# A change to a kernel

A Trainium2 kernel in raw Bass. Each change is traced through the code before it is run; then its result is given, and at the end why.

## The inputs

From the reference program:

~~~python
kernel_name = 'mk_perceiver_d1_seqx_r2_ac9f15'
~~~

The reference program's inputs, by name, type and shape:

~~~text
x: float32 [1, 256, 2048]
ctx_4096: float32 [1, 25088, 2048]
L0_attn_Wq: float32 [2048, 64, 32]
L0_attn_bq: float32 [64, 32]
L0_attn_Wk: float32 [2048, 64, 8]
L0_attn_bk: float32 [64, 8]
L0_attn_Wv: float32 [2048, 64, 8]
L0_attn_bv: float32 [64, 8]
L0_ffn_W_base: float32 [2048, 2048]
L0_ffn_b_base: float32 [2048]
L0_ffn_W_gate: float32 [8, 2048]
L0_ffn_A: float32 [8, 16, 2048]
L0_ffn_B: float32 [8, 2048, 16]
~~~

## The kernel

This version passes the check below. Parts that the changes do not touch are left out, as marked.

~~~python
from contextlib import ExitStack
import concourse.bass as bass
from concourse import mybir
F32 = mybir.dt.float32
U32 = mybir.dt.uint32
ALU = mybir.AluOpType
ACT = mybir.ActivationFunctionType
AX = mybir.AxisListType
F32R = mybir.dt.float32r
BF16 = mybir.dt.bfloat16
P = 128
BANK = 512
# ... lines 13 to 23 left out
def perceiver_block(nc, x, ctx, wq, bq, wk, bk, wv, bv, w_base, b_base, w_gate, lora_a, lora_b, out):
    _, TOK, DIM = x.shape
# ... lines 26 to 29 left out
    EXPERTS, RANK, _ = lora_a.shape
    OUTF = w_base.shape[0]
    TT = TOK // P
    DC = DIM // P
    KB = 512
# ... lines 35 to 38 left out
    ER = EXPERTS * RANK
    AG = ER + EXPERTS
    SCALE = 1.0 / float(DH) ** 0.5
    FB = OUTF // KB
    OCT = P // 8
    SQ = 32
    QR = P // SQ
    QF = DIM // QR
    RG = KB // SQ
    HALF = QF // 2
    CH = DC // 2
# ... lines 50 to 84 left out
    with ExitStack() as stack:
# ... lines 86 to 121 left out
        win = put(at_probs + 12 * KIB, "win", [P, P // SQ, DIM // QR])
# ... lines 123 to 126 left out
        b_nat = put(at_b, "b_nat", [P, DC, ER])
        quads = put(at_b, "quads", [P, TT, QR, P])
# ... lines 129 to 139 left out
        iota8 = sb("iota8", [P, EXPERTS])
# ... lines 141 to 201 left out
        gate_e = late("gate_e", [P, TT, EXPERTS])
        gate_s = late("gate_s", [P, TT])
        gate_r = late("gate_r", [P, TT])
        gate_p = late("gate_p", [P, TT, EXPERTS])
# ... lines 206 to 210 left out
        pick = late("pick", [P, TT, 2, EXPERTS])
        route = late("route", [P, TT, EXPERTS])
# ... lines 213 to 223 left out
        lg = late("lg", [P, TT, EXPERTS])
# ... lines 225 to 234 left out
        x_loaded = [[sem(f"x_loaded{t}_{half}") for half in range(2)] for t in range(TT)]
# ... lines 236 to 264 left out
        probs_moved = [sem(f"probs_moved{q}") for q in range(TT)]
# ... lines 266 to 269 left out
        acc_updated = sem("acc_updated")
# ... lines 271 to 290 left out
        b_loaded = sem("b_loaded")
# ... lines 292 to 294 left out
        att_shifted = sem("att_shifted")
        att_exped = sem("att_exped")
        att_out = sem("att_out")
        att_recip = sem("att_recip")
        att_normed = sem("att_normed")
        att_back = sem("att_back")
        a_summed = sem("a_summed")
        base_first = sem("base_first")
        base_kept = [sem(f"base_kept{t}") for t in range(TT)]
        o_kept = sem("o_kept")
        oc_ready = sem("oc_ready")
        router_kept = sem("router_kept")
        x1b_ready = sem("x1b_ready")
        x1_summed = sem("x1_summed")
        router_done = sem("router_done")
        gate_max = sem("gate_max")
        gate_exped = sem("gate_exped")
        hw_ready = sem("hw_ready")
        hwt_done = sem("hwt_done")
        hwt_ready = sem("hwt_ready")
        base_done = sem("base_done")
        y_ready = sem("y_ready")
        stored = sem("stored")
        x_dram = x[0].rearrange("(t p) d -> p t d", p=P)
        out_dram = out[0].rearrange("(t p) d -> p t d", p=P)
        wk_rows = wk.rearrange("(a c i) d h -> a i c (d h)", a=QR, i=SQ)
        wv_rows = wv.rearrange("(a c i) d h -> a i c (d h)", a=QR, i=SQ)
        wq_rows = wq_dram.rearrange("(a c i) n -> a i c n", a=QR, i=SQ)
        def w_hi(w):
            return (more_hi if w >= MORE_W and w // RING_CH % 2 else ch_hi)[:, w % RING_CH, :]
        def w_lo(w):
            return (more_lo if w >= MORE_W and w // RING_CH % 2 else ch_lo)[:, w % RING_CH, :]
        class Turn:
            def __init__(self, i, step, off=0):
                self.i, self.step, self.off, self.parity = i, step, off, (1 + step) % 2
                self.first = isinstance(i, int) and i < 0
# ... lines 331 to 337 stand in the diff
                return self.i * (2 * n) + n * (2 * self.off + 1 + self.step) + plus
        def x0_part(part, k):
            return part[:, k // TT * 4:k // TT * 4 + 4, k % TT * P:(k % TT + 1) * P]
        def piece_of(v, by_tiles):
            return (v % PIECES, v // PIECES) if by_tiles else (v // TT, v % TT)
        def out_bank(v, by_tiles):
            return END_BANKS[v] if by_tiles else OUT_BANK + v % 2
        FIRST = Turn(-1, 1)
        START = (Turn(0, 0), Turn(0, 1))
        PAIRS = (NB - 3) // 2
        WQ_PAIRS = DC // 2
        LAST_M = PAIRS - WQ_PAIRS
        assert LAST_M == OUTF // P - 1
        REST = (Turn(PAIRS, 0), Turn(PAIRS, 1))
        PIECE_AFTER = {6: 0, 8: 1, 9: 2, 11: 3, 13: 4, 15: 5}
        LATE_AFTER = {0: 6, 1: 7}
        SECOND_PIECE_AFTER = {7: 0, 8: 1, 9: 2, 11: 3, 13: 4, 15: 5}
        def in_pairs(eng, work):
            with eng.Fori(1, WQ_PAIRS) as i:
                for step in range(2):
                    work(Turn(i, step))
        def in_w_pairs(eng, work):
            with eng.Fori(0, PAIRS - WQ_PAIRS) as m:
                for step in range(2):
                    work(Turn(m, step, WQ_PAIRS), m)
        block = stack.enter_context(nc.Block())
        @block.sync
        def _(sp):
            def load_rows(j, src):
                sp.dma_start(raw[:, j % 2], src).then_inc(raw_loaded[j], 16)
            def ctx_rows(row0, j):
                return ctx[0, bass.ds(row0, KB), j * BANK:(j + 1) * BANK].rearrange("(t p) d -> p t d", p=P)
            def load_quarters(h, src, to=quart, done=quart_loaded):
                for a in range(QR):
                    sp.dma_start(to[a * SQ:(a + 1) * SQ, h], src(a)).then_inc(done[h], 16)
            def ctx_quarter(row0, h):
                return lambda a: ctx[0, bass.ds(row0, KB), a * QF + h * HALF:a * QF + (h + 1) * HALF].rearrange(
                    "(r j) x -> j r x", j=SQ)
            def load_in_chunks(to, src, a, done):
                sp.dma_start(to.rearrange("p (c a i) -> p a c i", a=QR, i=SQ)[:, a],
                             src[:, a * QF:(a + 1) * QF].rearrange("p (c i) -> p c i", i=SQ)).then_inc(done, 16)
            def load_win(m):
                for a in range(QR):
# ... lines 381 to 390 left out
            for t in range(TT):
                for half in range(2):
                    cols = slice(half * DIM // 2, (half + 1) * DIM // 2)
                    sp.dma_start(x_in[:, t, cols], x_dram[:, t, cols]).then_inc(x_loaded[t][half], 16)
# ... lines 395 to 397 left out
            for j in range(2):
                load_rows(j, ctx_rows(0, j))
            load_quarters(1, ctx_quarter(KB, 1))
            for j in range(2):
                sp.wait_ge(nat_ready[j], 1)
                load_rows(j + 2, ctx_rows(0, j + 2))
            def next_quarters(turn, h, src):
                sp.wait_ge(chunk_transposed, turn.times(DC, CH * (h + 1)))
                load_quarters(h, src)
            def move_next_probs(turn, q):
                sp.wait_ge(probs_ready, turn.times(TT, q + 1))
                for b in range(QR):
                    sp.dma_start(quads[b * SQ:(b + 1) * SQ, q], probs[:, q, b * P:(b + 1) * P]).then_inc(probs_moved[q], 16)
            def next_block(turn, m=None):
                step = turn.step if m is not None else None
                quarter = ctx_quarter
                next_quarters(turn, 0, quarter(turn.times(KB, KB), 0))
                if step == 1:
                    store_turned(m, 3)
                for j in range(2):
                    sp.wait_ge(nat_ready[j + 2], turn.times(1))
                    load_rows(j, ctx_rows(turn.times(KB), j))
                if step == 0:
                    store_turned(m, 0)
                if step == 1:
                    store_turned(m, 4)
                next_quarters(turn, 1, quarter(turn.times(KB, KB), 1))
                if step == 0:
                    store_turned(m, 1)
                for j in range(2):
                    if j == 1 and step == 1:
                        sp.wait_ge(wt_stored[4], m * 16 + 16)
                    sp.wait_ge(nat_ready[j], turn.times(1, 1))
                    load_rows(j + 2, ctx_rows(turn.times(KB), j + 2))
                    if j == 0 and step == 1:
                        sp.wait_ge(wt_stored[3], m * 16 + 16)
# ... lines 434 to 451 stand in the diff
            last_row0 = REST[1].times(KB)
            sp.wait_ge(chunk_transposed, DC * (NB - 1) + CH)
            store_turned(LAST_M, 3)
            for j in range(2):
                sp.wait_ge(nat_ready[j + 2], NB - 1)
# ... lines 457 to 464 stand in the diff
                             b_.rearrange("(a d) h -> a (d h)", a=1)).then_inc(bias_loaded, 16)
            load_w_rows(0, wk_rows)
            sp.wait_ge(nat_ready[0], NB)
            load_rows(2, ctx_rows(last_row0, 2))
            store_turned(LAST_M, 4)
            sp.wait_ge(nat_ready[1], NB)
            load_rows(3, ctx_rows(last_row0, 3))
            for k in range(5):
                sp.wait_ge(wt_stored[k], 16 * (LAST_M + 1))
            load_w_rows(1, wk_rows)
            for j in range(2, PIECES):
                sp.wait_ge(nat_ready[j], NB)
                load_w_rows(j, wk_rows)
            sp.dma_start(side_rows[32:32 + REP, 0:QKC],
                         bq.rearrange("d (g j) -> j (d g)", j=REP), allow_slow_non_contiguous=True).then_inc(bias_loaded, 16)
            for a in range(QR):
                load_in_chunks(side_rows[64:64 + EXPERTS, :], w_gate, a, gate_loaded)
            for n, rows in ((1, wq_rows), (2, wv_rows)):
                for j in range(PIECES):
                    sp.wait_ge(nat_ready[j], NB + n)
                    load_w_rows(j, rows)
            def store_qk(n, w, of):
                for t in range(TT):
                    sp.wait_ge(qk_split, TT * n + t + 1)
                    for at, slots in STACK_RUNS[w]:
                        sp.dma_start(qk_dram[w, t, at:at + slots.stop - slots.start].rearrange("s g m d -> m (s g) d"),
                                     of[:, t, slots].rearrange("p s (g d) -> p (s g) d", d=DH)).then_inc(qk_stored, 16)
            def heads_back(w, to):
                sp.wait_ge(qk_stored, 3 * TT * (2 - w) * 16)
                for m in range(0, P, SLICE):
                    for t in range(TT):
                        at = P // TT * t
                        sp.dma_start(to[at:at + STACK, m:m + SLICE],
                                     qk_dram[w, t, :, :, m:m + SLICE].rearrange("s g m d -> (s g) m d")).then_inc(qk_back, 16)
            store_qk(0, 1, k_nat)
            sp.wait_ge(nat_ready[0], NB + 3)
            for a in range(QR):
# ... lines 502 to 516 left out
        def _(pool):
            pool.memset(ident[:, :], 0.0).then_inc(consts_set, 1)
            pool.memset(ones[:, :], 1.0).then_inc(consts_set, 1)
            pool.iota(iota8[:, :], [[1, EXPERTS]], base=0, channel_multiplier=0,
# ... lines 521 to 527 left out
            for t in range(TT):
                pool.memset(acc[:, t, :], 0.0).then_inc(acc_updated, 1)
# ... lines 530 to 540 left out
            with pool.Fori(0, WQ_PAIRS) as i:
                for step in range(2):
                    pool.dma_start(wq_in[:], wq[bass.ds(i * (2 * P) + step * P, P)].rearrange("p d h -> p (d h)")
                                   ).then_inc(wq_loaded, 16)
                    split_block(Turn(i, step), range(2))
                    pool.wait_ge(wq_loaded, i * 32 + 16 * step + 16)
                    pool.tensor_tensor(w4[:, :, 0], w4[:, :, 0], w4[:, :, 1], ALU.add).then_inc(wq_half, 1)
                    pool.tensor_tensor(w4[:, :, 2], w4[:, :, 2], w4[:, :, 3], ALU.add).then_inc(wq_half, 1)
                    pool.wait_ge(wq_half, i * 4 + 2 * step + 2)
                    pool.tensor_tensor(wq_out[:], w4[:, :, 0], w4[:, :, 2], ALU.add).then_inc(wq_summed, 1)
                    pool.wait_ge(wq_summed, i * 2 + step + 1)
                    pool.dma_start(wq_dram[bass.ds(i * (2 * P) + step * P, P)], wq_out[:]).then_inc(wq_stored, 16)
                    pool.wait_ge(wq_stored, i * 32 + 16 * step + 16)
                    split_block(Turn(i, step), range(2, PIECES))
# ... lines 555 to 562 left out
            def w_pair(turn, m):
                if turn.step == 1:
# ... lines 565 to 594 left out
            def sums(src, out, rows, before):
                quads = src[rows].rearrange("p (n j) -> p n j", j=REP)
                first, second = half_sum[0][rows], half_sum[1][rows]
                pool.tensor_tensor(first, quads[:, :, 0], quads[:, :, 1], ALU.add).then_inc(a_summed, 1)
                pool.tensor_tensor(second, quads[:, :, 2], quads[:, :, 3], ALU.add).then_inc(a_summed, 1)
                pool.wait_ge(a_summed, before + 2)
                for c in range(PC):
                    cols = slice(c * P, (c + 1) * P)
                    to = out[rows, cols].rearrange("p (a b g) -> p b a g", a=QR, b=PC)
                    pool.tensor_tensor(to, first[:, cols].rearrange("p (b a g) -> p b a g", a=QR, b=PC),
                                       second[:, cols].rearrange("p (b a g) -> p b a g", a=QR, b=PC),
                                       ALU.add).then_inc(a_summed, 1)
                pool.wait_ge(a_summed, before + 2 + PC)
            pool.wait_ge(gate_loaded, 16 * QR)
            sums(side_rows, gate_sum, slice(64, 64 + EXPERTS), 0)
            pool.wait_ge(a_loaded, 16 * QR)
            sums(a_nat, a_sum, slice(0, P), 2 + PC)
# ... lines 612 to 620 left out
            def add_bias(piece):
                t, cols = piece // FB, slice(piece % FB * KB, (piece % FB + 1) * KB)
# ... lines 623 to 625 left out
                pool.tensor_tensor(x2_b[:, t, cols], acc[:, t, cols], b_base_all[:, cols], ALU.add).then_inc(x1b_ready, 1)
# ... lines 627 to 633 left out
        def _(act):
# ... lines 635 to 646 left out
            def hi_chunk(number, c):
                act.wait_ge(chunk_transposed, number + 1)
                if not isinstance(number, int) or number >= RING_CH:
# ... lines 650 to 659 left out
            def softmax(turn, q):
# ... lines 661 to 663 left out
                if turn.by_dma:
                    to = to.rearrange("p (b t j) -> p t b j", b=QR, t=KT)
                    of = of.rearrange("p (t b j) -> p t b j", b=QR, t=KT)
# ... lines 667 to 671 left out
            def probs_group(turn, q):
                if turn.by_dma:
# ... lines 674 to 677 left out
            def row_piece(turn, j):
                hi_piece(j, turn.times(16, 16), turn.times(8, 2 * j + 2 - 8), None if turn.first else out_ready)
            def late_row_piece(turn, j):
                hi_piece(j, turn.times(16), turn.times(8, 2 * j + 2 - 16), None if turn.second else out_ready)
# ... lines 682 to 684 left out
            def iteration(turn):
                late = {} if turn.first else {8: 2, 11: 3} if turn.second else {LEAD: 2, 7: 3}
                for c in range(LEAD, DC if turn.last else DC + LEAD):
                    hi_chunk(turn.times(DC, c), c)
                    if c == LEAD and not turn.first:
                        for q in range(TT):
                            softmax(turn, q)
                    if c == (7 if turn.second else 5) and not turn.first:
# ... lines 693 to 696 left out
                    rows = FIRST_ROWS if turn.first else SECOND_ROWS if turn.second else ROWS
# ... lines 698 to 779 left out
            def v_group(k):
                t, half = k // 2, k % 2
                act.wait_ge(plain_done, H_V + k + 1)
                for j in range(2):
                    rows, col = slice(DH * j, DH * (j + 1)), (KVH + 1) * j + 4 * half
# ... lines 785 to 795 left out
            for w in range(RING_CH, PRE_W + RING_CH):
# ... lines 797 to 801 left out
                if k == GATE_AFTER:
                    hi_group(G_GATE, G_GATE, ag_hi[:, :, ER:AG],
                             ps[:, MID_BANK + G_GATE % 2, 0:DC * EXPERTS].rearrange("p (c n) -> p c n", c=DC))
# ... lines 805 to 807 left out
                if k == GSUM_AFTER:
                    hi_group(G_GSUM, G_GSUM, sum_hi[:, :, ER:AG],
                             ps[:, MID_BANK + G_GSUM % 2, 0:PC * EXPERTS].rearrange("p (c n) -> p c n", c=PC))
# ... lines 811 to 834 left out
            for half in range(2):
                act.wait_ge(att_back, half + 1)
                for t in range(TT):
                    act.activation(o_nat[:, t].rearrange("p (d g) -> p g d", g=KVH)[:, 4 * half:4 * half + 4, :],
                                   ps[:, MID_BANK + half, :].rearrange("p (g t d) -> p t g d", g=4, t=TT)[:, t],
                                   ACT.Copy, accum_out=o_sum[:, t, half:half + 1]).then_inc(o_kept, 1)
# ... lines 841 to 859 left out
        def _(dve):
# ... lines 861 to 871 left out
            def lo_x_tile(g0, tile):
                for k in range(tile * X_GROUPS // TT, (tile + 1) * X_GROUPS // TT):
                    c, t = slice((k % 4) * 4, (k % 4) * 4 + 4), slice((k // 4) * P, (k // 4 + 1) * P)
# ... lines 875 to 885 left out
            def normalise(t, src, dst):
                to = dst[:, t, :].rearrange("p (c a i) -> p a c i", a=QR, i=SQ)
                from_ = src[:, t, :].rearrange("p (a c i) -> p a c i", a=QR, i=SQ)
# ... lines 889 to 897 left out
            factors(0, slice(0, TT), 1, ln_a, ln_b)
            for t in range(TT):
                normalise(t, x_in, x_hat0)
            def lo_x0(k):
                lo_group(G_X0 + k, x0_part(xt_lo, k), bank4(X0_BANKS[k % X_RING]), x0_part(xt_hi, k))
            for k in range(X_GROUPS - LEAD):
                lo_x0(k)
            def transpose_chunk(number, c, blocks):
                if not isinstance(number, int) or number >= RING_TR:
                    dve.wait_ge(chunk_split, number + 1 - RING_TR)
                zeroth = isinstance(number, int) and number < DC
                if c % CH == 0:
                    if zeroth:
                        dve.wait_ge(quart0_loaded[c // CH % 2], 16 * QR)
                    else:
                        dve.wait_ge(quart_loaded[c // CH % 2], blocks)
                src = (quart0 if zeroth else quart)[:, c // CH % 2].rearrange("p r (c i) -> p c r i", i=SQ)[:, c % CH]
                dve.transpose(tr[:, c % RING_TR, :].rearrange("p (r i) -> p r i", i=SQ), src).then_inc(chunk_transposed, 1)
            def lo_chunk(number, c):
                dve.wait_ge(chunk_hi, number + 1)
                dve.tensor_tensor(ch_lo[:, c % RING_CH, :], tr[:, c % RING_TR, :], ch_hi[:, c % RING_CH, :].bitcast(F32),
                                  ALU.subtract).then_inc(chunk_split, 1)
            for c in range(AHEAD):
                transpose_chunk(c, c, 0)
            for c in range(LEAD):
                lo_chunk(c, c)
                transpose_chunk(c + AHEAD, c + AHEAD, 0)
                lo_x0(X_GROUPS - LEAD + c)
            def maximum(turn, q):
                new, old = 1 - turn.parity, turn.parity
                if q == 0:
                    dve.wait_ge(max_ready, turn.times(TT))
                    dve.wait_ge(scores_ready, turn.times(1))
                else:
                    dve.wait_ge(chunk_used, turn.times(DC))
                dve.tensor_reduce(blk_max[:, q:q + 1], ps[:, SCORE_BANK + TT * new + q, :], AX.X, ALU.max,
                                  negate=True).then_inc(blkmax_ready, 1)
                dve.wait_ge(blkmax_ready, turn.times(TT, q + 1 - TT))
# ... lines 936 to 942 stand in the diff
                dve.wait_ge(denom_scaled, turn.times(1))
                dve.tensor_tensor(denom[:, :], denom_s[:, :], row_sum[:, :], ALU.add).then_inc(denom_ready, 1)
            def add_pieces(turn, vs):
                for v in vs:
                    dc, q = piece_of(v, turn.over)
                    piece = acc[:, q, dc * BANK:(dc + 1) * BANK]
                    dve.wait_ge(out_ready, turn.times(8, v + 1 - 8))
                    dve.scalar_tensor_tensor(piece, piece, alpha[:, 1 - turn.parity, q:q + 1],
                                             ps[:, out_bank(v, turn.over), :],
                                             ALU.mult, ALU.add).then_inc(acc_updated, 1)
            def add_late_piece(turn, v):
                dc, q = piece_of(v, False)
                piece = acc[:, q, dc * BANK:(dc + 1) * BANK]
                dve.wait_ge(out_ready, turn.times(8, v + 1 - 16))
# ... lines 957 to 963 stand in the diff
                src = probs[:, q].rearrange("p (t m) -> p t m", t=KT) if turn.by_dma else bank4(q)
                lo_group(turn.times(TT, G_PT + q - TT), pt_lo[:, q], src, pt_hi[:, q])
            ADD_AFTER = {10: 0, 12: 1, 13: 2, 15: 3, 17: 4}
            ADD_LATE_AFTER = {3: 5, 5: 6, 7: 7}
            def turn_win(m, k):
                if k == 0:
                    dve.wait_ge(win_loaded, m * 64 + 64)
                elif k < 4:
                    if k >= 2:
                        dve.wait_ge(wt_stored[k - 2], m * 16 + 16)
                else:
                    dve.wait_ge(win_summed, m + 1)
                if k < 4:
                    src, dst = win[:].rearrange("p r (c i) -> p c r i", i=SQ)[:, 4 * k:4 * k + 4], stages[k % 2]
                else:
                    src, dst = stage[:].rearrange("p (r c i) -> p c r i", r=4, i=SQ), stage2
                dve.transpose(dst[:].rearrange("p (c r j) -> p c r j", c=4, j=SQ), src).then_inc(win_turned, 1)
            def iteration(turn, m=None):
                lagging = not turn.first and not turn.second
                if not turn.first:
                    for q in range(TT):
                        maximum(turn, q)
                for c in range(LEAD, DC if turn.last else DC + LEAD):
                    lo_chunk(turn.times(DC, c), c)
                    if c in ADD_LATE_AFTER and lagging:
                        add_late_piece(turn, ADD_LATE_AFTER[c])
                    if c == (7 if turn.second else 5) and not turn.first:
                        if turn.by_dma:
                            for q in range(TT):
# ... lines 993 to 1003 stand in the diff
                        turn_win(m, TURN_AFTER[turn.step, c])
            iteration(FIRST)
            for turn in START:
                iteration(turn)
            in_pairs(dve, iteration)
            in_w_pairs(dve, iteration)
            for turn in REST:
                iteration(turn, LAST_M)
            for q in range(TT):
                maximum(end, q)
            add_pieces(REST[1], (4,))
            for v in (5, 6):
                add_late_piece(end, v)
            probs_group(end, 0)
            add_late_piece(end, 7)
            rescale(end)
            dve.wait_ge(denom_ready, NB + 1)
            link(dve.reciprocal(denom_s[:, :], denom[:, :]))
            link(dve.tensor_tensor(old_scale[:, :], alpha[:, 1 - end.parity, :], denom_s[:, :], ALU.mult))
            dve.wait_ge(x_again, 16)
            rescaled = {}
            def piece_at(v):
                dc, q = piece_of(v, True)
                return dc, q, slice(dc * BANK, (dc + 1) * BANK)
            def old_piece(v):
                dc, q, cols = piece_at(v)
                chain[0] += 1
                rescaled[v] = chain[0]
                dve.scalar_tensor_tensor(acc[:, q, cols], acc[:, q, cols], old_scale[:, q:q + 1], x_nat[:, q, cols],
                                         ALU.mult, ALU.add).then_inc(dve_step, 1)
            def finish_piece(v):
                dc, q, cols = piece_at(v)
                dve.wait_ge(dve_step, rescaled[v])
                dve.wait_ge(out_ready, end.times(8, v + 1 - 8))
                dve.scalar_tensor_tensor(acc[:, q, cols], ps[:, out_bank(v, True), :], denom_s[:, q:q + 1], acc[:, q, cols],
                                         ALU.mult, ALU.add).then_inc(acc_updated, 1)
                dve.wait_ge(acc_updated, 8 * (NB - 1) + 2 + v + 1)
                last = dve.bn_stats(stats[:, q, dc, :], acc[:, q, cols])
                if dc == PIECES - 1:
                    link(last)
            def normalise_half(t, half):
                to = x_nat[:, t, half * DIM // 2:(half + 1) * DIM // 2].rearrange("p (c a i) -> p a c i", a=QR, i=SQ)
                from_ = acc[:, t, :].rearrange("p (a c i) -> p a c i", a=QR, i=SQ)[:, :, half * CH:(half + 1) * CH]
# ... lines 1047 to 1059 left out
            factors(1, slice(0, 1), 0, ln_a, ln_b)
            for half in range(2):
                normalise_half(0, half)
# ... lines 1063 to 1072 left out
            factors(1, slice(1, 2), 1, ln_a, ln_b)
            for half in range(2):
                normalise_half(1, half)
# ... lines 1076 to 1131 left out
            for w in range(RING_CH, PRE_W + RING_CH):
# ... lines 1133 to 1138 left out
                if k == GATE_AFTER:
                    lo_group(G_GATE, ag_lo[:, :, ER:AG],
                             ps[:, MID_BANK + G_GATE % 2, 0:DC * EXPERTS].rearrange("p (c n) -> p c n", c=DC), ag_hi[:, :, ER:AG])
                if k == SUM_AFTER:
                    lo_group(G_SUM, sum_lo[:, :, 0:ER], bank4(MID_BANK + G_SUM % 2), sum_hi[:, :, 0:ER])
                if k == GSUM_AFTER:
                    lo_group(G_GSUM, sum_lo[:, :, ER:AG],
                             ps[:, MID_BANK + G_GSUM % 2, 0:PC * EXPERTS].rearrange("p (c n) -> p c n", c=PC), sum_hi[:, :, ER:AG])
# ... lines 1147 to 1178 left out
            for t in range(TT):
# ... lines 1180 to 1182 left out
                dve.tensor_scalar(oc_nat[:, t, :].rearrange("p (c a x) -> p a c x", c=PC, a=QR),
                                  o_nat[:, t, :].rearrange("p (a c x) -> p a c x", c=PC, a=QR),
# ... lines 1185 to 1208 left out
            factors(2, slice(0, TT), 1, ln3_a, ln3_b, of=var3)
# ... lines 1210 to 1221 left out
            link(dve.tensor_tensor(gate_p[:, :, :], gate_e[:, :, :],
                                   gate_r[:, :].unsqueeze(2).broadcast_to([P, TT, EXPERTS]), ALU.mult))
# ... lines 1224 to 1241 left out
            for t in range(TT):
                dve.tensor_tensor(hw[:, t, :].rearrange("p (e r) -> p e r", e=EXPERTS),
                                  router_u[:, t, 0:ER].rearrange("p (e r) -> p e r", e=EXPERTS),
                                  route[:, t, :].unsqueeze(2).broadcast_to([P, EXPERTS, RANK]),
# ... lines 1246 to 1251 left out
            def with_base(ob):
                for t in range(TT):
                    piece = slice(ob * KB, (ob + 1) * KB)
                    link(dve.scalar_tensor_tensor(x2_b[:, t, piece], base_x[:, t, piece], ln3_a[:, t:t + 1], x2_b[:, t, piece],
                                                  ALU.mult, ALU.add))
            def result(ob):
                for t in range(TT):
                    piece = slice(ob * KB, (ob + 1) * KB)
# ... lines 1260 to 1273 left out
        def _(pe):
# ... lines 1275 to 1279 left out
            def group(g, bank, ins, back=RING):
                if not isinstance(g, int) or g >= back:
# ... lines 1282 to 1285 left out
            def x_groups(n, g0, src, tiles=range(TT)):
                for k in [k for k in range(X_GROUPS) if k // 4 in tiles]:
                    if k % 2 == 0:
                        pe.wait_ge(xhat_ready, TT + k // 2 + 1)
                    if k % 4 == 0 or k == 6:
                        pe.wait_ge(acc_updated, 8 * (NB - 1) + 2 + PIECES + k // 3)
# ... lines 1292 to 1308 left out
            def chunk_scores(turn, c):
                if turn.first and c % 4 == 0:
                    pe.wait_ge(lo_drained, G_X0 + TT * (c // 4 + 1))
                pe.wait_ge(chunk_split, turn.times(DC, c + 1))
                for q in range(TT):
                    last = product(SCORE_BANK + TT * turn.parity + q, x_part(xt_hi, c, q), x_part(xt_lo, c, q),
                                   ch_hi[:, c % RING_CH, :], ch_lo[:, c % RING_CH, :], start=(c == 0), stop=(c == DC - 1))
                    if q == 0 and c == DC - 1:
                        last.then_inc(scores_ready, 1)
                last.then_inc(chunk_used, 1)
            def probs_group(turn, q):
                pe.wait_ge(probs_ready, turn.times(TT, q + 1 - TT))
                group(turn.times(TT, G_PT + q - TT), q, [probs[:, q, a * P:(a + 1) * P] for a in range(4)])
            def weighted_piece(turn, v):
                if turn.over and v in (0, PIECES - 1):
                    pe.wait_ge(lo_drained, turn.times(TT, G_PT - 1 + (v > 0)))
                elif turn.by_dma and v < TT:
                    pe.wait_ge(lo_drained, turn.times(TT, G_PT - 1 + v))
                elif v == 0:
                    pe.wait_ge(lo_drained, turn.times(TT, G_PT))
                dc, q = piece_of(v, turn.over)
                pe.wait_ge(nat_ready[dc], turn.times(1))
                if not turn.over or v < TT:
                    pe.wait_ge(acc_updated, turn.times(8, v + 1 - 8))
                for t in range(KT):
                    last = product(out_bank(v, turn.over), pt_hi[:, q, t, :], pt_lo[:, q, t, :],
                                   nat_hi[:, dc, t, :], nat_lo[:, dc, t, :], start=(t == 0), stop=(t == KT - 1))
                last.then_inc(out_ready, 1)
            def late_piece(turn, v):
                dc, q = piece_of(v, False)
                pe.wait_ge(nat_ready[dc], turn.times(1, -1))
                pe.wait_ge(acc_updated, turn.times(8, v + 1 - 16))
                for t in range(KT):
                    last = product(out_bank(v, False), pt_hi[:, q, t, :], pt_lo[:, q, t, :],
                                   nat_hi[:, dc, t, :], nat_lo[:, dc, t, :], start=(t == 0), stop=(t == KT - 1))
                last.then_inc(out_ready, 1)
            def iteration(turn):
                lagging = not turn.first and not turn.second
                for c in range(DC):
# ... lines 1348 to 1354 stand in the diff
                    if c in pieces and not turn.first:
                        weighted_piece(turn, pieces[c])
            iteration(FIRST)
            for turn in START:
                iteration(turn)
            in_pairs(pe, iteration)
            in_w_pairs(pe, lambda turn, m: iteration(turn))
            for turn in REST:
                iteration(turn)
            end = Turn(NB // 2, 0)
            for q in range(TT):
                late_piece(end, 6 + q)
                probs_group(end, q)
            for v in range(TT * PIECES):
                weighted_piece(end, v)
                if v == PIECES + 1:
                    x_groups(1, G_X1, x_nat, tiles=(0,))
            bias = (side_rows[0:1, 0:QKC], side_rows[32:32 + REP, 0:QKC], side_rows[0:1, QKC:2 * QKC])
            bias_ones = (ones[0:1, :], ones[32:32 + REP, :], ones[0:1, :])
            def projection(n, c, t):
                last = product(QKV_BANKS[n] + t, x_part(xt_hi, c, t), x_part(xt_lo, c, t),
                               nat_hi[:, c // 4, c % 4, :], nat_lo[:, c // 4, c % 4, :],
                               start=False, stop=(c == DC - 1))
                if c == DC - 1:
                    last.then_inc(qkv_done, 1)
                elif c % 4 == 3 and t == TT - 1:
                    last.then_inc(w_used, 1)
            def projection_bias(n, t):
                pe.matmul(ps[:, QKV_BANKS[n] + t, :], bias_ones[n], bias[n], start=True, stop=False)
            pe.wait_ge(bias_loaded, 3 * 16)
            pe.wait_ge(acc_updated, 8 * (NB - 1) + 2 + PIECES)
            for t in range(TT):
                pe.wait_ge(lo_drained, G_X1 + X_GROUPS // TT * t + (1 if t else PIECES))
                projection_bias(0, t)
                for c in range(DC):
                    if c % 4 == 0:
                        pe.wait_ge(nat_ready[c // 4], NB + 1)
                        pe.wait_ge(lo_drained, G_X1 + X_GROUPS // TT * t + c // 4 + 1)
                    projection(0, c, t)
                    if t == 0 and c == DC - 1:
                        x_groups(1, G_X1, x_nat, tiles=(1,))
            for n in (1, 2):
                if n == 1:
                    pe.wait_ge(acc_updated, 8 * NB + 2)
                if n == 2:
                    pe.wait_ge(qk_rested, TT)
                for t in range(TT):
                    projection_bias(n, t)
                for c in range(DC):
                    if c % 4 == 0:
                        pe.wait_ge(nat_ready[c // 4], NB + n + 1)
                    for t in range(TT):
                        projection(n, c, t)
            def split_done(w):
                if by_pool(w):
                    pe.wait_ge(pool_split, pool_splits(w))
                else:
                    pe.wait_ge(chunk_split, dve_splits(w))
            def base_chunk(w):
                ob, c = w // DC, w % DC
                split_done(w)
                for t in range(TT):
                    if c == 0 and ob:
                        pe.wait_ge(base_kept[t], ob)
                    last = product(t, x_part(xt_hi, c, t), x_part(xt_lo, c, t),
                                   w_hi(w), w_lo(w), start=(c == 0), stop=(c == DC - 1))
                    if c == DC - 1 and t == 0:
# ... lines 1422 to 1429 stand in the diff
                                         start=True, stop=True)
                last.then_inc(att_scores, 1)
            def chunk_cols(src, c):
                return src[:, c * P:(c + 1) * P]
            def gate_group(g, src, count):
                pe.wait_ge(lo_drained, g - 1)
                for c in range(count):
                    last = pe.transpose(ps[:, MID_BANK + g % 2, c * EXPERTS:(c + 1) * EXPERTS],
                                        chunk_cols(src[64:64 + EXPERTS], c),
                                        ident[64:64 + EXPERTS, 64:64 + EXPERTS])
                last.then_inc(group_done, 1)
            for w in range(PRE_W):
                base_chunk(w)
                if w in A_AFTER:
                    if 0 in A_AFTER[w]:
                        pe.wait_ge(a_loaded, 16 * QR)
                        pe.wait_ge(qk_rested, 2 * TT)
                    for g in A_AFTER[w]:
                        group(G_A + g, MID_BANK + (G_A + g) % 2, [chunk_cols(a_nat, 4 * g + a) for a in range(4)])
                if w == GATE_AFTER:
                    pe.wait_ge(gate_loaded, 16 * QR)
                    gate_group(G_GATE, side_rows, DC)
                if w == SUM_AFTER:
                    pe.wait_ge(a_summed, 2 * (2 + PC))
                    group(G_SUM, MID_BANK + G_SUM % 2, [chunk_cols(a_sum, a) for a in range(PC)])
                if w == GSUM_AFTER:
                    gate_group(G_GSUM, gate_sum, PC)
                if w in V_AFTER:
                    if 0 in V_AFTER[w]:
                        for t in range(TT):
                            pe.wait_ge(v_copied[t], 2)
                    for k in V_AFTER[w]:
                        t, half = k // 2, k % 2
                        plain_group(H_V + k, [v_dup[:, t, 4 * half + a].rearrange("p r e -> p (r e)") for a in range(4)])
                if w == PRE_W - 2:
                    pe.wait_ge(qk_back, 16 * 2 * TT * (P // SLICE))
                    pe.wait_ge(lo_drained, G_GSUM + 1)
                    pair_scores(0)
            pair_scores(1)
            def rows_out(oo):
                pe.wait_ge(plain_drained, h_att(oo) + 1)
                if oo == 8:
                    pe.wait_ge(att_normed, 2)
                for mm in range(4):
                    col = (oo % 8 // 2 * 4 + mm) * 2 * (KVH + 1)
                    for t in range(TT):
                        last = pe.matmul(ps[64 * t:64 * t + DH, OUT_BANK + oo % 2, col:col + 2 * (KVH + 1)],
                                         att_t[:, oo % 4, mm, 64 * t:64 * t + DH], v_t[:, t, 4 * oo + mm, :],
                                         start=True, stop=True)
                last.then_inc(att_out, 1)
            def router_chunks(first, end_):
                for c in range(first, end_):
                    for t in range(TT):
                        if c == 0:
                            pe.wait_ge(base_kept[t], FB)
                        last = product(t, x_part(xt_hi, c, t), x_part(xt_lo, c, t), ag_hi[:, c, :], ag_lo[:, c, :],
                                       start=(c == 0), stop=(c == DC - 1))
                    if c == DC - 1:
                        last.then_inc(router_done, 1)
            for o in range(OCT + 2):
                if 2 <= o < OCT:
                    pe.wait_ge(att_shifted, o - 1)
                    pair_scores(o)
                if 1 <= o <= OCT:
# ... lines 1494 to 1500 stand in the diff
                    rows_out(o - 2)
                if o < OCT:
                    for w in range(W_AT[o], W_AT[o + 1]):
                        base_chunk(w)
                if o == OCT:
                    router_chunks(0, 4)
            router_chunks(4, 8)
            pe.wait_ge(att_normed, 4)
            for g in range(KVH):
                last = pe.transpose(ps[:, MID_BANK + g // 4, (g % 4) * P:(g % 4 + 1) * P], o_norm[:, g, :], ident[:, :])
                if g % 4 == 3:
                    last.then_inc(att_back, 1)
            router_chunks(8, 14)
            pe.wait_ge(plain_drained, h_att(OCT - 1) + 1)
            for t in range(TT):
                pe.wait_ge(oc_ready, t + 1)
                group(G_OC + t, PLAIN_BANK + t, [chunk_cols(oc_nat[:, t], c) for c in range(PC)], back=t + 1)
            router_chunks(14, DC)
            for t in range(TT):
                pe.wait_ge(lo_drained, G_OC + t + 1)
                if t == 0:
                    pe.wait_ge(o_kept, 2 * TT)
                for c in range(PC):
                    last = product(MID_BANK + t, x_part(oc_hi, c, t), x_part(oc_lo, c, t), sum_hi[:, c, :], sum_lo[:, c, :],
                                   start=(c == 0), stop=(c == PC - 1))
                last.then_inc(router_done, 1)
            def sum_chunks(ob):
                for c in range(PC):
                    w = BASE_W + PC * ob + c
                    split_done(w)
                    for t in range(TT):
                        last = product(SUM_BANKS[ob] + t, x_part(oc_hi, c, t), x_part(oc_lo, c, t),
                                       w_hi(w), w_lo(w), start=(c == 0))
                    last.then_inc(chunk_used, 1)
            def experts_out(ob):
                for t in range(TT):
# ... lines 1537 to 1553 left out
STACK_RUNS = (((0, slice(0, 3)), (3, slice(0, 2)), (5, slice(0, 1))), ((0, slice(0, 3)), (3, slice(1, 3)), (5, slice(2, 3))))
# ... lines 1555 to 1582 left out
~~~

## The check

Each version is built for the chip and then run in the instruction-level simulator with its race detector on. The run must end, and the outputs must be finite and agree with the reference within bounds. A version can fail by a data race, a semaphore race, a deadlock, NaN or inf, wrong values, a read of memory that it has not written, or a refusal by the build. The simulator fills memory that was never written with NaN and refuses most reads of bytes that still belong to an earlier tile.

## Change 1, to the kernel above

~~~diff
--- before.py
+++ after.py
@@ -331,7 +331,7 @@
                 self.last = isinstance(i, int) and 2 * i + 1 + step == NB - 1
                 self.over = isinstance(i, int) and 2 * i + 1 + step == NB
                 self.second = isinstance(i, int) and 2 * i + 1 + step == 1
-                self.by_dma = not (self.first or self.second or self.over)
+                self.by_dma = not (isinstance(i, int) and 2 * i + 1 + step <= 2 or self.over)
             def times(self, n, plus=0):
                 if isinstance(self.i, int):
                     return n * (2 * self.i + 1 + self.step) + plus
@@ -434,18 +434,22 @@
                         load_win(m + 1)
                 if step == 0:
                     store_turned(m, 2)
-                for q in range(TT):
-                    move_next_probs(turn, q)
+                if not (turn.first or turn.second):
+                    for q in range(TT):
+                        move_next_probs(turn, q)
             for turn in START:
                 next_block(turn)
             in_pairs(sp, next_block)
             sp.wait_ge(wq_stored, 16 * DC)
             load_win(0)
             in_w_pairs(sp, next_block)
-            def load_expert(e):
-                sp.dma_start(b_nat[:, :, e * RANK:(e + 1) * RANK],
-                             lora_b[e].rearrange("(o p) r -> p o r", p=P)).then_inc(b_loaded, 16)
+            def load_experts(half):
+                cols = slice(half * CH, (half + 1) * CH)
+                for e in range(EXPERTS):
+                    sp.dma_start(b_nat[:, cols, e * RANK:(e + 1) * RANK],
+                                 lora_b[e].rearrange("(o p) r -> p o r", p=P)[:, cols]).then_inc(b_loaded, 16)
             next_block(REST[0], LAST_M)
+            load_experts(1)
             def load_w_rows(j, src):
                 for a in range(QR):
                     sp.dma_start(w_rows[j][a * SQ:(a + 1) * SQ], src[a][:, 4 * j:4 * j + 4, :]).then_inc(w_rows_loaded[j], 16)
@@ -457,8 +461,7 @@
                 load_rows(j, ctx_rows(last_row0, j))
             sp.dma_start(x_nat[:], x_dram).then_inc(x_again, 16)
             sp.wait_ge(lo_drained, G_PT + TT * (NB - 1))
-            for e in range(EXPERTS):
-                load_expert(e)
+            load_experts(0)
             sp.wait_ge(chunk_transposed, DC * NB)
             for col, b_ in enumerate((bk, bv)):
                 sp.dma_start(side_rows[0:1, col * QKC:(col + 1) * QKC],
@@ -936,7 +939,6 @@
                 dve.tensor_tensor(neg_max[:, new, q:q + 1], neg_max[:, old, q:q + 1],
                                   blk_max[:, q:q + 1], ALU.min).then_inc(max_ready, 1)
             def rescale(turn):
-                dve.wait_ge(acc_updated, turn.times(8, 2 - 8))
                 dve.wait_ge(denom_ready, turn.times(1))
                 dve.wait_ge(alpha_ready, turn.times(TT))
                 dve.tensor_tensor(denom_s[:, :], denom[:, :], alpha[:, 1 - turn.parity, :], ALU.mult).then_inc(denom_scaled, 1)
@@ -957,7 +959,7 @@
                 dve.scalar_tensor_tensor(piece, piece, alpha[:, turn.parity, q:q + 1], ps[:, out_bank(v, False), :],
                                          ALU.mult, ALU.add).then_inc(acc_updated, 1)
             def turn_probs(turn, q):
-                dve.wait_ge(probs_moved[q], turn.times(16 * QR, -16 * QR))
+                dve.wait_ge(probs_moved[q], turn.times(16 * QR, -2 * 16 * QR))
                 dve.transpose(probs[:, q].rearrange("p (t i a) -> p t a i", t=KT, a=QR),
                               quads[:, q].rearrange("p a (t j) -> p t a j", t=KT)).then_inc(group_done, 1)
             def probs_group(turn, q):
@@ -993,11 +995,10 @@
                                 turn_probs(turn, q)
                         for q in range(TT):
                             probs_group(turn, q)
+                        rescale(turn)
                     n = c + AHEAD
                     if n < DC or not turn.last:
                         transpose_chunk(turn.times(DC, n), n, turn.times(16 * QR, 16 * QR * (n // DC)))
-                    if c == 7 and not turn.first:
-                        rescale(turn)
                     if c in ADD_AFTER and not turn.first:
                         add_pieces(turn, (ADD_AFTER[c],))
                     if m is not None and (turn.step, c) in TURN_AFTER:
@@ -1348,7 +1349,7 @@
                     chunk_scores(turn, c)
                     if c in LATE_AFTER and lagging:
                         late_piece(turn, LATE_AFTER[c])
-                    if c == 3 and turn.second:
+                    if c == (3 if turn.second else 1) and not (turn.first or turn.by_dma):
                         for q in range(TT):
                             probs_group(turn, q)
                     pieces = SECOND_PIECE_AFTER if turn.second else PIECE_AFTER
@@ -1422,8 +1423,8 @@
                         last.then_inc(base_first, 1)
                 last.then_inc(chunk_used, 1)
             def pair_scores(o):
-                for t in range(TT):
-                    for m in range(8 * o, 8 * o + 8):
+                for m in range(8 * o, 8 * o + 8):
+                    for t in range(TT):
                         at = slice(P // TT * t, P // TT * t + STACK)
                         last = pe.matmul(ps[64 * t:64 * t + DH, MID_BANK + o % 2, (m % 8) * DH:(m % 8 + 1) * DH],
                                          q_t[at, m, :], k_t[at, m, :],
@@ -1494,7 +1495,7 @@
                     pe.wait_ge(att_exped, o)
                     plain_group(h_att(o - 1), [att_e[:, (o - 1) % 2, a * P:(a + 1) * P] for a in range(4)])
                     if o == B_STEP:
-                        pe.wait_ge(b_loaded, 16 * EXPERTS)
+                        pe.wait_ge(b_loaded, 2 * 16 * EXPERTS)
                         for k in range(DC // 4):
                             plain_group(H_B + k, [b_nat[:, 4 * k + a, :] for a in range(4)])
                 if o >= 2:
~~~

### Trace

1. The diff, hunk by hunk.
 - `by_dma` becomes false for the int turn numbered 2 (number = `2*i+1+step`). It touches `probs`, PSUM banks 0 and 1, and `group_done`.
 - `next_block` skips `move_next_probs` for the first and second turns (`quads`, `probs_moved`).
 - `load_expert` becomes `load_experts(half)`. Half 1 is issued right after `next_block(REST[0], LAST_M)`, half 0 at the old place (`b_nat`, `b_loaded`).
 - `rescale` loses its `acc_updated` wait.
 - `turn_probs` waits for 64 fewer on `probs_moved`.
 - DVE's `rescale` moves from c == 7 to just after `probs_group` (c == 7 in the second turn, else 5).
 - PE's `probs_group` runs at c == 3 in turn 1 and c == 1 in turn 2.
 - `pair_scores` swaps its loops.
 - The `b_loaded` threshold doubles.

2. Which turns move probs? `FIRST` is number 0, `START` is 1 and 2, and Fori turns are symbolic, so their `by_dma` stays true. `REST` is NB-2 and NB-1; `end` is NB, which is `over`. `move_next_probs(turn, q)` waits `probs_ready >= TT*n + q + 1`, and softmax of turn n yields `TT*(n-1)+q+1`, so block n moves the probs of turn n+1. Skipping n = 1 drops the move for turn 2. Block 2 moves for turn 3, and `REST[0]` moves for NB-1. `turn_probs` now waits 64n-128: 64 at turn 3, 128 at turn 4, 64(NB-3) at NB-1. Moves complete for turns 3 to n number n-2, each giving 64. The counts agree.

3. Turn 2 on PE. At c = 0, `late_piece(turn, 6)`; at c = 1, `late_piece(turn, 7)` and then the two groups, waiting `probs_ready >= TT+q+1` = 3 and 4. Can this lock up? The late piece 7 waits `acc_updated >= 16+8-16 = 8`: two memsets and six adds, the sixth being `ADD_LATE_AFTER[3]` on DVE, a wait that stood at this place before. The softmax on ACT comes at c == LEAD and needs `maximum`, which needs all of turn 1's scores, already issued by PE. ACT's `probs_group` at c == 5 then needs the group. Nothing before LEAD on ACT or DVE in the printed lines needs the new group. With `chunk_used` at 34 after c = 1, chunk 5 needs 38-RING_CH, met for a ring of four or more. PE's first weighted piece comes at c = 6. No cycle appears.

4. Are `pt_hi` and `pt_lo` overwritten while late pieces read them? Pieces 6 and 7 are issued before both groups, and the Trainium skill's tensor engine page says MATMULs start and complete in program order. `group_done` from the group therefore follows the late reads, and the split follows `group_done`. Consumption: turn 2 is not `by_dma`, so `weighted_piece` at v == 0 waits `lo_drained >= 2*TT+G_PT`, the count after both groups of turn 2. That closes it.

5. Banks 0 and 1 in turn 2. The previous users are turn 1's groups. PE's own v == 0 wait in turn 1, `lo_drained >= TT+G_PT`, has already seen them drained whatever `RING` is. DVE takes `bank4(q)` as source since `by_dma` is false, and ACT's softmax writes the plain layout from the same flag. The hidden waits of ACT lines 661 to 677 are not shown; the same non-DMA form serves turn 1 and `end`.

6. The removed wait in `rescale`. It required 8(n-1)+2, which at c == 5 would stand ahead of `add_late_piece(turn, 7)`, so removal fits the move. Does anything depend on it? Turn n's add v reads acc as written in turn n-1. PE's piece waits `acc_updated >= 8(n-1)+v+1`, while turn n-1's add v makes 8(n-1)+v-5; DVE then waits `out_ready`. That is covered. In turn 1 the thresholds are 1 and 2: could a DVE add supply the second count in place of Pool's second memset? PE first waits `nat_ready[0] >= 1`. The incrementing line is left out; the printed SP waits show it frees `raw`, and `split_block` runs on Pool, after the memsets in its printed order. With Pool's increments ahead of it the count 2 already stands. This is the least visible point, and no printed line breaks it.

7. The end of the loop: `add_late_piece(end, 7)` precedes `rescale(end)`, then `old_piece`, which reads that acc piece. The wait that proved the add landed is gone. However `rescale` waits `denom_scaled` and DVE then waits `denom_ready >= NB+1`, both raised by later DVE instructions; the Trainium skill describes VectorE's queue as strict FIFO and the next operation as held until the pipe empties. The code counts on this elsewhere too, since only the last `bn_stats` is linked. The read is behind a completed later instruction.

8. The moved `rescale`. It now precedes late add 7 of the same turn, which reads `alpha[:, turn.parity]`. Could ACT overwrite that slot early, if `denom_ready` was its proxy? Softmax of turn n+1 needs `neg_max`, raised by `maximum` on DVE after all of iteration n, so the late add is finished. `rescale` itself reads `alpha[:, 1-parity]` after `alpha_ready >= TT*n`. `row_sum` was made by that softmax. It is harmless.

9. `b_nat` and `quads` share `at_b`. `quads` is TT*QR*P*4 = 2*4*128*4 = 4096 bytes. `b_nat` has DC = 16 chunks of ER = 128 values (`sums(a_nat, ...)` uses all P rows), so half 1 starts at 8*128*4 = 4096, exactly past `quads`. Half 0 still waits `lo_drained >= G_PT+TT*(NB-1)`, after the last transpose from `quads`. Another tenant of the upper 4096 bytes would be at risk, such as `win` at `at_probs + 12 * KIB`, still live for `LAST_M`; the address of `at_b` is left out and nothing printed shows an overlap. Source shape: `(o p) r -> p o r` gives [128, 16, RANK], sliced to 8 on both sides. Total increments are 2*16*EXPERTS, as the new wait says.

10. `pair_scores`: each matmul is its own group with `start=True, stop=True` in its own columns. t = 0 writes partitions from 0 and t = 1 from 64, different quadrants, so alternating row tiles do not meet in one bank and quadrant. The PSUM page of the Trainium skill reports different quadrants of one bank as clean. `last` is still m = 8o+7, t = TT-1, so `att_scores` follows all sixteen matmuls.

11. Forecast: the riskiest new access is the early `load_experts(1)` write beside live `quads`, closed by the 4096-byte boundary; next is the dropped `acc_updated` wait, closed by PE's waits. Some risk stays in left-out address lines. A pass is expected.

Verdict before the run: it passes the check (chance of passing: 80 in 100).

### Result

The version passed the check. It also gave the right result on a Trainium2 chip.

## Why change 1 passed

A near version deadlocked:

~~~text
DeadlockException: Deadlock detected!
simulate(): machine quiescent with 21 timeline(s) still parked — deadlock:
  core 0 I-1564: parked on SemWait { wait: SyncWait { sync_type: semaphore, id: 129, ant_name: Some("chunk_transposed"), wait_mode: sem_ge_imm, wait_value: Some(41), wait_reg: None }, receive_overhead_ns: 4 }
  core 0 I-214: parked on SemWait { wait: SyncWait { sync_type: semaphore, id: 129, ant_name: Some("chunk_transposed"), wait_mode: sem_ge_imm, wait_value: Some(48), wait_reg: None }, receive_overhead_ns: 0 }
[cut]
~~~

From that version to this one:

~~~diff
--- before.py
+++ after.py
@@ -940,5 +940,4 @@
                                   blk_max[:, q:q + 1], ALU.min).then_inc(max_ready, 1)
             def rescale(turn):
-                dve.wait_ge(acc_updated, turn.times(8, 2 - 8))
                 dve.wait_ge(denom_ready, turn.times(1))
                 dve.wait_ge(alpha_ready, turn.times(TT))
~~~

The likeliest place to break was the moved `rescale(turn)`. In a lagging turn it now runs at c == 5, after `add_late_piece` for piece 6 and before piece 7, which `ADD_LATE_AFTER` puts at c == 7.

The near version still had `dve.wait_ge(acc_updated, turn.times(8, 2 - 8))`. Turn 1 asks for 2, which the two Pool memsets give. Turn 2 asks for 10, but only 9 exist by then: two memsets, adds 0 to 4 of turn 1, and late adds 5 and 6. The tenth is DVE's own late add 7, further down the same instruction stream, so DVE waits for itself.

The message fits. `chunk_transposed` 41 matches ACT's `hi_chunk` for c = 8 of turn 2, and 48 matches SP's `next_quarters` for half 1 of that block. DVE's `transpose_chunk` follows `rescale` at c == 5, so neither count arrives. The printed part does not name DVE's wait, so this pairing is likely rather than stated.

Deleting that wait is the only difference. The arithmetic does not need it: `rescale` works on `denom`, `alpha` and `row_sum`, guarded by `denom_ready` and `alpha_ready`. The deciding rule comes from the code: a wait cannot be met by a later instruction of the same queue.

The trace in hindsight. Step 6 decided it: the removed wait needed 8(n-1)+2 and "would stand ahead of `add_late_piece(turn, 7)`, so removal fits the move", which is the near version's deadlock. For turn 2 that is 10 against 9.

Step 10 stretches its source: the clean result for different quadrants of one bank was measured between two different engines, while for two TensorE row tiles the same page quotes AWS that they cannot access one bank at the same time. The right result on the chip agrees with step 10, but the page does not support it.

Step 5 leaned on left-out ACT lines, step 6 on the left-out line that increments `nat_ready`, and step 9 on the left-out address `at_b`. The pass settles these for the simulator, and the right result on the chip agrees for that run.

To carry over. When an instruction group moves earlier in one engine's stream, recount each wait it carries at the new place, for the first lagging turn too, and check that no needed increment comes from that engine's own later instructions.
